# A change to a kernel

A Trainium2 kernel in raw Bass. Each change is traced through the code before it is run; then its result is given, and at the end why.

## The kernel

This version passes the check below. Parts that the changes do not touch are left out, as marked.

~~~python
from contextlib import ExitStack
import numpy as np
import concourse.bass as bass
from concourse import mybir
F32 = mybir.dt.float32
U32 = mybir.dt.uint32
ALU = mybir.AluOpType
ACT = mybir.ActivationFunctionType
AX_X = mybir.AxisListType.X
P = 128
EPS = 1e-5
SELU_SCALE = 1.0507009873554805
SELU_ALPHA = 1.6732632423543772
# ... lines 14 to 19 stand in the diff
    L, _, QKV = wqkv_d.shape
    HD = QKV // 3
    DH = 64
    PAIRS = HD // P
    DF = wf1_d.shape[2]
    FT = DF // P
    E = ewi_d.shape[0]
    KT = S // P
    NT = B * KT
# ... lines 29 to 38 stand in the diff
            return ctx.enter_context(nc.sbuf_tensor(name, shape, dt))
        def ps(name):
            return ctx.enter_context(nc.psum_tensor(name, [P, 512], F32))
# ... lines 42 to 49 stand in the diff
        CE = sb("CE", [P, B])
        CB = sb("CB", [P, B, P])
        WM = sb("WM", [P, 6 * D])
        WQKV = sb("WQKV", [P, QKV])
        WR = sb("WR", [P, HD])
        WO = sb("WO", [P, PAIRS, D])
        WF1 = sb("WF1", [P, DF])
        WF2 = sb("WF2", [P, FT, D])
        BF1 = sb("BF1", [P, FT])
        LN = sb("LN", [P, LNP, D])
        U = sb("U", [P, PAIRS])
        V_ = sb("V_", [P, PAIRS])
        RT = sb("RT", [P, S])
        ident = sb("ident", [P, P])
        Q = sb("Q", [P, 2, 2, S])
        K = sb("K", [P, 2 * PAIRS, S])
        VV = sb("VV", [P, 2, KT, P])
        PR = sb("PR", [P, 4, S])
        PT = sb("PT", [P, 2, 2, KT, S])
        VEC = sb("VEC", [P, PAIRS, S])
        F = sb("F", [P, FT, S])
        Y = sb("Y", [P, KT, D])
        Z = sb("Z", [P, KT, D])
        YT = sb("YT", [P, S])
# ... lines 74 to 80 stand in the diff
        ST = sb("ST", [P, NT, 6])
        MV = sb("MV", [P, NT, 2])
        VE = sb("VE", [P, NT])
        RS = sb("RS", [P, NT])
        HALF = sb("HALF", [P, NT])
# ... lines 86 to 88 left out
        EWO = VEC[:, :, :].rearrange("p a b -> p (a b)").rearrange("p (e f d) -> p e f d", e=E, f=FT)
        HID = PT[:, 0].rearrange("p a b c -> p (a b c)").rearrange("p (s f n) -> p s f n", s=2, f=FT)
        EX = PR
        RL = F
        ACC = Z
        TOP = sb("TOP", [P, KT, 8])
        TIX = sb("TIX", [P, KT, 8], U32)
        TIF = sb("TIF", [P, KT, 8])
        W12 = sb("W12", [P, KT, 2, E])
        WS = sb("WS", [P, KT, 2])
        WG = sb("WG", [P, KT, E])
        IOTA = sb("IOTA", [P, E])
        SB = [ps(f"SB{i}") for i in range(3)]
        TB = [ps(f"TB{i}") for i in range(2)]
        PVB = ps("PVB")
        PJ = [ps(f"PJ{i}") for i in range(2)]
        FB = [SB[0], SB[1], SB[2], PVB]
        ld_x, ld_c, ld_k, ld_moe, ld_ewo = (sem(n) for n in ("ld_x", "ld_c", "ld_k", "ld_moe", "ld_ewo"))
        ld_q = sem("ld_q")
        ld_o = sem("ld_o")
        ident_ok = sem("ident_ok")
        dve_ok = sem("dve_ok")
# ... lines 111 to 126 stand in the diff
            xt = x_d.rearrange("b (t p) d -> p (b t) d", p=P)
            ot = out_d.rearrange("b (t p) d -> p b t d", p=P)
            sp.dma_start(X[:, :].rearrange("p (t d) -> p t d", d=D), xt).then_inc(ld_x, 16)
            sp.dma_start(CT[:, :], c_d).then_inc(ld_c, 16)
            sp.dma_start(WM[:, :], wmod_d).then_inc(ld_c, 16)
            def load_q(l):
                sp.dma_start(WR[:, :], wr_d[l]).then_inc(ld_q, 16)
                sp.dma_start(WQKV[:, :], wqkv_d[l]).then_inc(ld_q, 16)
            def load_o(l):
                sp.dma_start(WO[:, :, :], wo_d[l].rearrange("(a p) d -> p a d", p=P)).then_inc(ld_o, 16)
                sp.dma_start(WF1[:, :], wf1_d[l]).then_inc(ld_o, 16)
                sp.dma_start(WF2[:, :, :], wf2_d[l].rearrange("(a p) d -> p a d", p=P)).then_inc(ld_o, 16)
                sp.dma_start(BF1[:, :], bf1_d[l]).then_inc(ld_o, 16)
                for n, row in enumerate((ln1g_d, ln1b_d, ln2g_d, ln2b_d)):
# ... lines 141 to 162 stand in the diff
                sp.wait_ge(fin_ok, g + 1)
                sp.dma_start(ot[:, g], X[:, g * S:(g + 1) * S].rearrange("p (t d) -> p t d", d=D)).then_inc(st_out, 16)
            sp.wait_ge(st_out, 16 * B)
        @block.gpsimd
        def _(pool):
            nc.gpsimd.memset(ident[:, :], 0.0).then_inc(ident_ok, 1)
            pool.wait_ge(ident_ok, 1)
            nc.gpsimd.affine_select(out=ident[:, :], in_=ident[:, :], compare_op=ALU.not_equal, fill=1.0, base=0,
                                    pattern=[[-1, P]], channel_multiplier=1).then_inc(ident_ok, 1)
            nc.gpsimd.iota(IOTA[:, :], [[1, E]], base=0, channel_multiplier=0,
# ... lines 173 to 175 left out
            def rstd(n, tiles):
                pool.wait_ge(var_ok, n)
                nc.gpsimd.tensor_tensor(RS[:, 0:tiles], VE[:, 0:tiles], HALF[:, 0:tiles], ALU.pow).then_inc(rstd_ok, 1)
            rstd(1, NT)
            with pool.Fori(0, L * B) as it:
                tiles = pool.snap(it * STEPS)
                for t in range(STEPS):
# ... lines 183 to 191 stand in the diff
                    wait_alone(pool, ee_ok, tiles + (j + 1))
                    e = EX[:, j % 4, :]
                    nc.gpsimd.tensor_scalar(e, e, 1.0, -1.0, ALU.min, ALU.add).then_inc(et_ok, 1)
        @block.scalar
        def _(act):
# ... lines 197 to 262 stand in the diff
                    u, f = divmod(j, FT)
                    bias = GBI[:, f:f + 1] if u == 0 else EBI[:, u - 1, f:f + 1]
                    act.wait_ge(e1_ok, tiles + (j + 1))
                    if j >= 4:
                        act.wait_ge(eh_ok, tiles + (j - 3))
                    nc.scalar.activation(EX[:, j % 4, :], FB[j % 4][:, :], ACT.Exp, bias=bias).then_inc(ee_ok, 1)
        @block.vector
        def _(dve):
            v = nc.vector
            def norm_stats(src, tiles, link, n):
                for t in range(tiles):
                    last = v.bn_stats(ST[:, t, :], src[:, t * D:(t + 1) * D])
                link(last)
                for t in range(tiles):
                    last = v.bn_aggr(MV[:, t, :], ST[:, t, :])
                link(last)
                v.tensor_scalar(VE[:, 0:tiles], MV[:, 0:tiles, 1], EPS, None, ALU.add).then_inc(var_ok, 1)
                wait_alone(dve, rstd_ok, n)
            def normalise(dst, src, tiles, link):
                for t in range(tiles):
                    last = v.tensor_scalar(dst[:, t * D:(t + 1) * D], src[:, t * D:(t + 1) * D], MV[:, t, 0:1],
                                           RS[:, t:t + 1], ALU.subtract, ALU.mult)
                link(last)
            def row(ap):
                return ap.unsqueeze(1).to_broadcast([P, KT, D])
            def tk(ap):
                return ap.rearrange("p (t d) -> p t d", d=D)
            def chain(base):
                n = [0]
                def link(ins):
                    n[0] += 1
                    ins.then_inc(dve_ok, 1)
                    if isinstance(base, int):
                        dve.wait_ge(dve_ok, base + n[0])
                    else:
                        wait_alone(dve, dve_ok, base + n[0])
                return link, n
            link, n0 = chain(0)
            dve.wait_ge(exp_c, 1)
            link(v.tensor_scalar(CE[:, :], CE[:, :], 1.0, None, ALU.add))
# ... lines 303 to 309 stand in the diff
                for b in range(B):
                    dve.wait_ge(mod_ok, n * B + b + 1)
                    last = v.tensor_copy(MOD[:, b, :], PJ[b % 2][:, 0:3 * D])
                    last.then_inc(mod_in, 1)
                dve.wait_ge(mod_in, (n + 1) * B)
            def modulated(n, link):
                norm_stats(X, NT, link, n)
                normalise(H, X, NT, link)
                for b in range(B):
                    h = tk(H[:, b * S:(b + 1) * S])
                    last = v.scalar_tensor_tensor(out=h, in0=row(MOD[:, b, D:2 * D]), scalar=1.0, in1=h,
                                                  op0=ALU.add, op1=ALU.mult)
                link(last)
                for b in range(B):
                    h = tk(H[:, b * S:(b + 1) * S])
                    v.tensor_tensor(h, h, row(MOD[:, b, 0:D]), ALU.add).then_inc(norm_ok, 1)
            def take_transposed(n):
                for b in range(B):
                    dve.wait_ge(tr_ok, n * B + b + 1)
                    v.tensor_copy(HT[:, b * S:(b + 1) * S], TB[b % 2][:, :]).then_inc(tr_in, 1)
            def signed_gate(link):
                g = MOD[:, :, 2 * D:3 * D]
                a, s = tk(Y[:, :, :].rearrange("p a b -> p (a b)")), tk(Z[:, :, :].rearrange("p a b -> p (a b)"))
                link(v.scalar_tensor_tensor(out=a, in0=g, scalar=-1.0, in1=g, op0=ALU.mult, op1=ALU.max))
                link(v.tensor_scalar(a, a, 0.25, None, ALU.max))
                link(v.tensor_scalar(s, g, 0.0, 2.0, ALU.is_ge, ALU.mult))
                link(v.scalar_tensor_tensor(out=g, in0=s, scalar=-1.0, in1=a, op0=ALU.add, op1=ALU.mult))
            take_mod(0)
            dve.wait_ge(ld_x, 16)
# ... lines 339 to 355 stand in the diff
                    def take_pt(t):
                        p, r = divmod(t, TPP)
                        h, q = divmod(r, KT)
                        dve.wait_ge(pt_ok, tiles + (t + 1))
                        if p >= 2 and r == 0:
                            dve.wait_ge(pv_ok, it * PAIRS + (p - 1))
                        v.tensor_copy(PT[:, p % 2, h, :, q * P:(q + 1) * P],
                                      TB[t % 2][:, :].rearrange("p (t d) -> p t d", d=P)).then_inc(pt_in, 1)
                    for t in range(STEPS):
                        if t >= 1:
                            reciprocal(t - 1)
                        dve.wait_ge(score_ok, tiles + (t + 1))
                        v.tensor_reduce(NMX[:, t % 8:t % 8 + 1], SB[t % 3][:, :], AX_X, ALU.max, negate=True
# ... lines 369 to 412 stand in the diff
            GLINKS = 8 + UNITS - 1
            with dve.Fori(0, B) as g:
                tiles = dve.snap(g * TILES)
                links = dve.snap(g * GLINKS + before2)
                link, n3 = chain(links)
                def positive(j):
                    u, f = divmod(j, FT)
                    bias = GBI[:, f:f + 1] if u == 0 else EBI[:, u - 1, f:f + 1]
                    dve.wait_ge(ee_ok, tiles + (j + 1))
                    v.tensor_scalar(RL[:, j % 4, :], FB[j % 4][:, :], bias, 0.0, ALU.add, ALU.max).then_inc(er_ok, 1)
                def selu(j):
                    u, f = divmod(j, FT)
# ... lines 425 to 428 left out
                    v.scalar_tensor_tensor(out=HID[:, u % 2, f, :], in0=EX[:, j % 4, :], scalar=SELU_ALPHA,
                                           in1=RL[:, j % 4, :], op0=ALU.mult, op1=ALU.add).then_inc(eh_ok, 1)
                def top2():
                    for t in range(KT):
                        last = v.max(TOP[:, t, :], Y[:, t, :])
                    link(last)
                    for t in range(KT):
                        last = v.max_index(TIX[:, t, :], TOP[:, t, :], Y[:, t, :])
# ... lines 437 to 441 left out
                    for t in range(KT):
                        for k in range(2):
                            last = v.tensor_scalar(W12[:, t, k, :], IOTA[:, :], TIF[:, t, k:k + 1], TOP[:, t, k:k + 1],
# ... lines 445 to 447 left out
                def take_out(u):
                    dve.wait_ge(e2_ok, g * UNITS + (u + 1))
                    bias = GBO[:, :] if u == 0 else EBO[:, u - 1, :]
                    ins = v.scalar_tensor_tensor(out=y, in0=tk(PJ[u % 2][:, :]), scalar=SELU_SCALE, in1=row(bias),
                                                 op0=ALU.mult, op1=ALU.add)
                    ins.then_inc(ey_ok, 1)
# ... lines 454 to 457 left out
                    for t in range(KT):
# ... lines 459 to 461 left out
                        else:
                            last = v.scalar_tensor_tensor(out=ACC[:, t, :], in0=Y[:, t, :], scalar=w,
# ... lines 464 to 476 left out
                v.tensor_tensor(x, x, ACC[:, :, :].rearrange("p a b -> p (a b)"), ALU.add).then_inc(fin_ok, 1)
                assert n3[0] == GLINKS, n3
        @block.tensor
        def _(pe):
            mm = nc.tensor.matmul
            def mod_rows(n):
                for b in range(B):
# ... lines 484 to 486 left out
                    mm(PJ[b % 2][:, 0:3 * D], CB[:, b, :], WM[:, n * 3 * D:(n + 1) * 3 * D], start=True, stop=True
                       ).then_inc(mod_ok, 1)
            def transposes(bank, src, done):
                for t in range(KT):
                    last = nc.tensor.transpose(bank[:, t * P:(t + 1) * P], src[:, t * P:(t + 1) * P], ident[:, :])
                last.then_inc(done, 1)
            def transpose_all(n):
                for b in range(B):
                    pe.wait_ge(norm_ok, n * B + b + 1)
                    if b >= 2:
                        pe.wait_ge(tr_in, n * B + b - 1)
                    transposes(TB[b % 2], H[:, b * S:(b + 1) * S], tr_ok)
            pe.wait_ge(cb_ok, 1)
            pe.wait_ge(ld_c, 32)
# ... lines 501 to 538 stand in the diff
                           ).then_inc(score_ok, 1)
                    def turn(t):
                        pe.wait_ge(prob_ok, tiles + (t + 1))
                        if t >= 2:
                            pe.wait_ge(pt_in, tiles + (t - 1))
# ... lines 544 to 600 stand in the diff
                def hidden(u):
                    for f in range(FT):
                        j = u * FT + f
                        if j >= 4:
                            pe.wait_ge(er_ok, tiles + (j - 3))
                        w = GWI[:, f * P:(f + 1) * P] if u == 0 else EWI[:, u - 1, f * P:(f + 1) * P]
                        mm(FB[j % 4][:, :], w, HT[:, bass.ts(g, S)], start=True, stop=True).then_inc(e1_ok, 1)
                def second(u):
                    pe.wait_ge(eh_ok, tiles + (u + 1) * FT)
                    if u >= 2:
                        pe.wait_ge(ey_ok, g * UNITS + (u - 1))
                    for q in range(KT):
                        for f in range(FT):
                            w = GWO[:, f, :] if u == 0 else EWO[:, u - 1, f, :]
                            last = mm(PJ[u % 2][:, q * P:(q + 1) * P], HID[:, u % 2, f, q * P:(q + 1) * P], w,
                                      start=(f == 0), stop=(f == FT - 1))
                    last.then_inc(e2_ok, 1)
# ... lines 618 to 623 left out
def kernel(**inputs):
# ... lines 625 to 627 left out
    B, S, D = a["L0_attn_x"].shape
    L = a["L0_attn_W_qkv"].shape[0]
    FT = a["L0_attn_b_ff1"].shape[1] // P
    E = a["L0_ffn_exp_bi"].shape[0]
# ... lines 632 to 655 left out
~~~

## The check

Each version is built for the chip and then run in the instruction-level simulator with its race detector on. The run must end, and the outputs must be finite and agree with the reference within bounds. A version can fail by a data race, a semaphore race, a deadlock, NaN or inf, wrong values, a read of memory that it has not written, or a refusal by the build. The simulator fills memory that was never written with NaN and refuses most reads of bytes that still belong to an earlier tile. The race detector takes semaphore waits and drains, with what follows from them, as order. Queue order serves between TensorE's matmuls and transposes, except in the row-tile case below; on another engine it does not order a compute instruction's write after an earlier compute instruction's read, whatever the distance. It also counts as data races, when nothing orders them, two engines on one PSUM bank and 32-partition quadrant, reads included; two matmuls from different row tiles of one tiling mode into one bank and quadrant; and two Pool instructions in which different Q7 cores both read or both write the same 16 partitions, the cores being counted from each operand's start partition. A wait on an engine's compute instruction covers its earlier compute instructions. Most reads of SBUF or PSUM bytes last written under another tensor's name are refused, padding included.

## Change 1, to the kernel above

~~~diff
--- before.py
+++ after.py
@@ -14,6 +14,13 @@
 def wait_alone(engine, signal, value):
     engine.wait_ge(signal, value)
     engine.nop(nofuse=True)
+def places(fills, first_bank):
+    on, found = [0, 0], {}
+    for n, key in enumerate(fills):
+        bank = (n + first_bank) % 2
+        on[bank] += 1
+        found[key] = (n + 1, bank, on[bank])
+    return found, on
 def adaln_block(nc, x_d, wqkv_d, wr_d, wo_d, u_d, v_d, ln1g_d, ln1b_d, wf1_d, bf1_d, wf2_d, bf2_d, ln2g_d, ln2b_d,
                 gwi_d, gbi_d, gwo_d, gbo_d, ewi_d, ebi_d, ewo_d, ebo_d, c_d, wmod_d, rt_d, out_d):
     B, S, D = x_d.shape
@@ -29,10 +36,23 @@
     STEPS = PAIRS * 2 * KT
     QS = DH ** -0.5
     TPP = 2 * KT
-    FILLS = 3 * PAIRS
+    LAST = PAIRS - 1
+    fill_at = {("o", 0): 4, ("h1", 0): 13, ("f2", 0): 23, ("h2", 0): 32}
+    fill_at |= {("f1", f): t for f, t in enumerate((15, 16, 18, 20))}
+    for p in range(PAIRS):
+        fill_at |= {("q", p + 1): p * TPP + 1, ("k", p + 1): p * TPP + 3, ("v", p + 1): p * TPP + 6}
+    fill_at["v", PAIRS] = STEPS
+    at_step = {t: key for key, t in fill_at.items()}
+    Y_AT, Z_AT, HTC_AT, H1_AT, H2_AT = 6, 25, LAST * TPP - 1, 13, 32
+    PROLOGUE, PRO_ON = places([("kr", p) for p in range(PAIRS)] + [("q", 0), ("k", 0), ("v", 0)], 0)
+    BODY, BODY_ON = places(sorted(fill_at, key=fill_at.get), len(PROLOGUE) % 2)
+    END, END_ON = places([("o", 0), ("h1", 0)] + [("f1", f) for f in range(FT)] + [("f2", 0), ("h2", 0)], 0)
+    LAYER_FILLS = len(PROLOGUE) + B * len(BODY)
+    LAYER_ON = [PRO_ON[k] + B * BODY_ON[k] for k in range(2)]
+    assert len(at_step) == len(fill_at) and (L * B) & (L * B - 1) == 0 and B & (B - 1) == 0
     UNITS = E + 1
     LNP = 5
-    LOADS_Q, LOADS_O = 2, 8
+    LOADS_Q, LOADS_O = 2, 9
     ctx = ExitStack()
     with ctx:
         def sb(name, shape, dt=F32):
@@ -42,8 +62,8 @@
         def sem(name):
             return ctx.enter_context(nc.semaphore(name))
         X = sb("X", [P, NT * D])
-        H = sb("H", [P, NT * D])
-        HT = sb("HT", [P, B * S])
+        H = sb("H", [P, (B + 1) * KT * D])
+        HT = sb("HT", [P, (B + 1) * S])
         HTC = sb("HTC", [P, S])
         MOD = sb("MOD", [P, B, 3 * D])
         CT = sb("CT", [P, B])
@@ -74,7 +94,7 @@
         GWI = sb("GWI", [P, DF])
         GWO = sb("GWO", [P, FT, D])
         GBI = sb("GBI", [P, FT])
-        EWI = sb("EWI", [P, E, DF])
+        EWI = K[:, :, :].rearrange("p a b -> p (a b)")[:, 0:E * DF].rearrange("p (e f) -> p e f", e=E)
         EBI = sb("EBI", [P, E, FT])
         GBO = sb("GBO", [P, D])
         EBO = sb("EBO", [P, E, D])
@@ -111,16 +131,22 @@
         var_ok, rstd_ok = sem("var_ok"), sem("rstd_ok")
         exp_c, cb_ok, mod_ok, mod_in = sem("exp_c"), sem("cb_ok"), sem("mod_ok"), sem("mod_in")
         norm_ok, tr_ok, tr_in = sem("norm_ok"), sem("tr_ok"), sem("tr_in")
-        kr_ok, kr_in = sem("kr_ok"), sem("kr_in")
         uv_ok, htc_ok = sem("uv_ok"), sem("htc_ok")
-        proj_ok, proj_in = sem("proj_ok"), sem("proj_in")
+        fill_ok = sem("fill_ok")
+        bank_in = [sem(f"bank{i}_in") for i in range(2)]
         score_ok, max_ok, exp_ok, rec_ok, prob_ok = (sem(n) for n in ("score_ok", "max_ok", "exp_ok", "rec_ok", "prob_ok"))
         pt_ok, pt_in, pv_ok, vec_in = sem("pt_ok"), sem("pt_in"), sem("pv_ok"), sem("vec_in")
-        wo_ok, h1_ok, h1t_ok, h1t_in, ff1_ok, relu_a, relu_d, ff2_ok, h2_ok, h2t_ok, h2t_in = (
-            sem(n) for n in ("wo_ok", "h1_ok", "h1t_ok", "h1t_in", "ff1_ok", "relu_a", "relu_d", "ff2_ok", "h2_ok",
-                             "h2t_ok", "h2t_in"))
+        h1_ok, h2_ok = sem("h1_ok"), sem("h2_ok")
         e1_ok, ee_ok, er_ok, et_ok, eh_ok, e2_ok, ey_ok, fin_ok, st_out = (
             sem(n) for n in ("e1_ok", "ee_ok", "er_ok", "et_ok", "eh_ok", "e2_ok", "ey_ok", "fin_ok", "st_out"))
+        def fills_before(l, b):
+            return l * LAYER_FILLS + b * len(BODY) + len(PROLOGUE)
+        def on_bank_before(k, l, b):
+            return l * LAYER_ON[k] + b * BODY_ON[k] + (PRO_ON[k] + 1)
+        def first_item(it):
+            return it < 1
+        def item_before(it):
+            return ((it + (B - 1)) & (B - 1)) + first_item(it)
         block = ctx.enter_context(nc.Block())
         @block.sync
         def _(sp):
@@ -141,22 +167,23 @@
                     sp.dma_start(LN[:, n, :], row[l].partition_broadcast(P)).then_inc(ld_o, 16)
                 sp.dma_start(LN[:, 4, :], bf2_d[l].partition_broadcast(P)).then_inc(ld_o, 16)
             load_q(0)
-            sp.dma_start(RT[:, :], rt_d).then_inc(ld_k, 16)
+            sp.dma_start(RT[:, :], rt_d).then_inc(ld_o, 16)
             sp.dma_start(U[:, :], u_d).then_inc(ld_k, 16)
             sp.dma_start(V_[:, :], v_d).then_inc(ld_k, 16)
             load_o(0)
             for dst, src in ((GWI[:, :], gwi_d), (GWO[:, :, :], gwo_d.rearrange("(a p) d -> p a d", p=P)),
-                             (GBI[:, :], gbi_d), (EWI[:, :, :], ewi_d.rearrange("e p f -> p e f")),
+                             (GBI[:, :], gbi_d),
                              (EBI[:, :, :], ebi_d), (GBO[:, :], gbo_d.partition_broadcast(P)),
                              (EBO[:, :, :], ebo_d.rearrange("e d -> (e d)").partition_broadcast(P).rearrange("p (e d) -> p e d", e=E))):
                 sp.dma_start(dst, src).then_inc(ld_moe, 16)
             with sp.Fori(1, L) as l:
-                wait_alone(sp, kr_ok, l * PAIRS)
-                wait_alone(sp, proj_ok, l * (B * FILLS))
+                wait_alone(sp, fill_ok, (l - 1) * LAYER_FILLS + (LAYER_FILLS - len(BODY) + BODY["v", PAIRS][0]))
                 load_q(l)
-                wait_alone(sp, h2t_in, l * B)
+                _, k, n = BODY["h2", 0]
+                wait_alone(sp, bank_in[k], on_bank_before(k, l, 0) + n)
                 load_o(l)
-            sp.wait_ge(wo_ok, L * B)
+            sp.wait_ge(fill_ok, L * LAYER_FILLS + END["o", 0][0])
+            sp.dma_start(EWI, ewi_d.rearrange("e p f -> p e f")).then_inc(ld_ewo, 16)
             for e in range(E):
                 sp.dma_start(EWO[:, e], ewo_d[e].rearrange("(a p) d -> p a d", p=P)).then_inc(ld_ewo, 16)
             for g in range(B):
@@ -183,9 +210,13 @@
                     wait_alone(pool, rec_ok, tiles + (t + 1))
                     pr = PR[:, t % 4, :]
                     nc.gpsimd.tensor_scalar(pr, pr, RC[:, t % 8:t % 8 + 1], 1.0, ALU.mult, ALU.mult).then_inc(prob_ok, 1)
-                rstd(it * 2 + 2, KT)
-                rstd(it * 2 + 3, KT)
-            rstd(2 * L * B + 2, NT)
+                    if t == Y_AT + 1:
+                        rstd(it * 2 + 2, KT)
+                    if t == Z_AT + 1:
+                        rstd(it * 2 + 3, KT)
+            rstd(2 * L * B + 2, KT)
+            rstd(2 * L * B + 3, KT)
+            rstd(2 * L * B + 4, NT)
             with pool.Fori(0, B) as g:
                 tiles = pool.snap(g * (UNITS * FT))
                 for j in range(UNITS * FT):
@@ -197,66 +228,71 @@
             act.wait_ge(ld_c, 32)
             nc.scalar.activation(CE[:, :], CT[:, :], ACT.Exp, scale=-1.0).then_inc(exp_c, 1)
             act.wait_ge(uv_ok, 1)
+            def take_q(p, bank):
+                for h in range(2):
+                    src = bank[h * DH:(h + 1) * DH, :]
+                    for r, bias in enumerate((U, V_)):
+                        c = p % PAIRS
+                        last = nc.scalar.activation(Q[r * DH:(r + 1) * DH, p % 2, h, :], src, ACT.Identity, scale=QS,
+                                                    bias=bias[h * DH:(h + 1) * DH, c:c + 1])
+                return last
+            def take_k(p, bank, row):
+                c = p % PAIRS
+                nc.scalar.copy(K[row:row + DH, 2 * c, :], bank[0:DH, :])
+                return nc.scalar.copy(K[row:row + DH, 2 * c + 1, :], bank[DH:P, :])
+            def take_v(p, bank):
+                return nc.scalar.copy(VV[:, p % 2], bank[:, :].rearrange("p (t d) -> p t d", d=P))
+            def take_fill(key, table, fills, slot):
+                kind, p = key
+                n, k, _ = table[key]
+                bank = PJ[k]
+                act.wait_ge(fill_ok, fills + n)
+                if kind == "q":
+                    take_q(p, bank).then_inc(bank_in[k], 1)
+                elif kind == "k":
+                    take_k(p, bank, 0).then_inc(bank_in[k], 1)
+                elif kind == "kr":
+                    take_k(p, bank, DH).then_inc(bank_in[k], 1)
+                elif kind == "v":
+                    take_v(p, bank).then_inc(bank_in[k], 1)
+                elif kind == "h1":
+                    nc.scalar.copy(YT[:, :], bank[:, :]).then_inc(bank_in[k], 1)
+                elif kind == "f1":
+                    nc.scalar.activation(F[:, p, :], bank[:, :], ACT.Relu, bias=BF1[:, p:p + 1]).then_inc(bank_in[k], 1)
+                elif kind == "h2":
+                    nc.scalar.copy(HT[:, bass.ts(slot, S)], bank[:, :]).then_inc(bank_in[k], 1)
+            def on_act(key):
+                return key[0] in ("q", "k", "kr", "v", "h1", "h2") or key[0] == "f1" and key[1] % 2 == 0
             with act.Fori(0, L) as l:
-                for p in range(PAIRS):
-                    act.wait_ge(kr_ok, l * PAIRS + (p + 1))
-                    bank = PJ[p % 2]
-                    nc.scalar.copy(K[DH:P, 2 * p, :], bank[0:DH, :])
-                    nc.scalar.copy(K[DH:P, 2 * p + 1, :], bank[DH:P, :]).then_inc(kr_in, 1)
+                start = act.snap(l * LAYER_FILLS)
+                for key in PROLOGUE:
+                    take_fill(key, PROLOGUE, start, 0)
                 with act.Fori(0, B) as b:
                     it = act.snap(l * B + b)
+                    slot = act.snap(item_before(it))
                     tiles = act.snap(it * STEPS)
-                    fills = act.snap(it * FILLS)
-                    def take_q(p):
-                        act.wait_ge(proj_ok, fills + (3 * p + 1))
-                        bank = PJ[(3 * p) % 2]
-                        for h in range(2):
-                            src = bank[h * DH:(h + 1) * DH, :]
-                            for r, bias in enumerate((U, V_)):
-                                last = nc.scalar.activation(Q[r * DH:(r + 1) * DH, p % 2, h, :], src, ACT.Identity, scale=QS,
-                                                            bias=bias[h * DH:(h + 1) * DH, p:p + 1])
-                        last.then_inc(proj_in, 1)
-                    def take_k(p):
-                        act.wait_ge(proj_ok, fills + (3 * p + 2))
-                        bank = PJ[(3 * p + 1) % 2]
-                        nc.scalar.copy(K[0:DH, 2 * p, :], bank[0:DH, :])
-                        nc.scalar.copy(K[0:DH, 2 * p + 1, :], bank[DH:P, :]).then_inc(proj_in, 1)
-                    def take_v(p):
-                        act.wait_ge(proj_ok, fills + (3 * p + 3))
-                        nc.scalar.copy(VV[:, p % 2], PJ[(3 * p + 2) % 2][:, :].rearrange("p (t d) -> p t d", d=P)
-                                       ).then_inc(proj_in, 1)
+                    fills = act.snap(fills_before(l, b))
                     def take_vec(p):
                         act.wait_ge(pv_ok, it * PAIRS + (p + 1))
                         nc.scalar.copy(VEC[:, p, :], PVB[:, :]).then_inc(vec_in, 1)
-                    take_q(0)
-                    take_k(0)
-                    take_v(0)
                     for t in range(STEPS):
                         act.wait_ge(max_ok, tiles + (t + 1))
                         if t >= 4:
                             act.wait_ge(pt_ok, tiles + (t - 3))
                         nc.scalar.activation(PR[:, t % 4, :], SB[t % 3][:, :], ACT.Exp, bias=NMX[:, t % 8:t % 8 + 1],
                                              accum_out=SUM[:, t % 8:t % 8 + 1]).then_inc(exp_ok, 1)
+                        if t in at_step and on_act(at_step[t]):
+                            take_fill(at_step[t], BODY, fills, slot)
                         p, r = divmod(t, TPP)
-                        if p + 1 < PAIRS:
-                            if r == 1:
-                                take_q(p + 1)
-                            if r == 3:
-                                take_k(p + 1)
-                            if r == 6:
-                                take_v(p + 1)
-                        if r == 6 and p >= 1:
+                        if r == 6 and 1 <= p < LAST:
                             take_vec(p - 1)
-                    take_vec(PAIRS - 1)
-                    act.wait_ge(h1t_ok, it + 1)
-                    nc.scalar.copy(YT[:, :], TB[0][:, :]).then_inc(h1t_in, 1)
-                    act.wait_ge(ld_o, (l + 1) * (16 * 9))
-                    for f in range(0, FT, 2):
-                        act.wait_ge(ff1_ok, it * FT + (f + 1))
-                        nc.scalar.activation(F[:, f, :], FB[f][:, :], ACT.Relu, bias=BF1[:, f:f + 1]).then_inc(relu_a, 1)
-                    act.wait_ge(h2t_ok, it + 1)
-                    nc.scalar.copy(HT[:, bass.ts(b, S)], TB[1][:, :]).then_inc(h2t_in, 1)
-            act.wait_ge(ld_moe, 16 * 7)
+                    take_vec(LAST - 1)
+                    take_fill(("v", PAIRS), BODY, fills, slot)
+                    take_vec(LAST)
+            for key in END:
+                if on_act(key):
+                    take_fill(key, END, L * LAYER_FILLS, B - 1)
+            act.wait_ge(ld_moe, 16 * 6)
             with act.Fori(0, B) as g:
                 tiles = act.snap(g * (UNITS * FT))
                 for j in range(UNITS * FT):
@@ -303,7 +339,7 @@
             link(v.reciprocal(CE[:, :], CE[:, :]))
             link(v.tensor_tensor(CE[:, :], CE[:, :], CT[:, :], ALU.mult))
             v.tensor_copy(CB[:, :, :], CE[:, :].unsqueeze(2).to_broadcast([P, B, P])).then_inc(cb_ok, 1)
-            dve.wait_ge(ld_k, 48)
+            dve.wait_ge(ld_k, 32)
             v.tensor_scalar(U[:, :], U[:, :], QS, None, ALU.mult)
             v.tensor_scalar(V_[:, :], V_[:, :], QS, None, ALU.mult).then_inc(uv_ok, 1)
             def take_mod(n):
@@ -339,17 +375,67 @@
             modulated(1, link)
             take_transposed(0)
             dve.wait_ge(tr_in, B)
+            v.tensor_copy(HTC[:, :], HT[:, 0:S])
+            v.memset(H[:, B * S:(B + 1) * S], 0.0)
+            v.memset(VEC[:, :, :].rearrange("p a b -> p (a b)"), 0.0).then_inc(htc_ok, 1)
+            dve.wait_ge(htc_ok, 1)
+            dve.sem_inc(bank_in[0], 1)
+            dve.sem_inc(bank_in[1], 1)
+            dve.sem_inc(vec_in, 1)
             signed_gate(link)
             before = n0[0]
-            LINKS = 11
+            LINKS = 9
+            y, z = Y[:, :, :].rearrange("p a b -> p (a b)"), Z[:, :, :].rearrange("p a b -> p (a b)")
+            def finish(n, it, slot, link, table, fills):
+                def bank_of(key):
+                    m, k, _ = table[key]
+                    dve.wait_ge(fill_ok, fills + m)
+                    return PJ[k], bank_in[k]
+                if n == 0:
+                    bank, free = bank_of(("o", 0))
+                    v.tensor_tensor(y, bank[:, :], H[:, bass.ts(slot, S)], ALU.add).then_inc(free, 1)
+                    wait_alone(dve, free, bank_total(table, ("o", 0)))
+                elif n in (1, 7):
+                    for t in range(KT):
+                        last = v.bn_stats(ST[:, t, :], (y, z)[n == 7][:, t * D:(t + 1) * D])
+                    link(last)
+                elif n in (2, 8):
+                    for t in range(KT):
+                        last = v.bn_aggr(MV[:, t, :], ST[:, t, :])
+                    link(last)
+                    v.tensor_scalar(VE[:, 0:KT], MV[:, 0:KT, 1], EPS, None, ALU.add).then_inc(var_ok, 1)
+                elif n in (3, 9):
+                    wait_alone(dve, rstd_ok, it * 2 + (2 if n == 3 else 3))
+                    normalise(*((y, y) if n == 3 else (z, z)), KT, link)
+                elif n == 4:
+                    link(v.tensor_tensor(tk(y), tk(y), row(LN[:, 0, :]), ALU.mult))
+                elif n == 5:
+                    v.tensor_tensor(tk(y), tk(y), row(LN[:, 1, :]), ALU.add).then_inc(h1_ok, 1)
+                elif n == 6:
+                    bank, free = bank_of(("f2", 0))
+                    v.tensor_tensor(tk(z), tk(bank[:, :]), row(LN[:, 4, :]), ALU.add).then_inc(free, 1)
+                    wait_alone(dve, free, bank_total(table, ("f2", 0)))
+                elif n == 10:
+                    link(v.tensor_tensor(tk(z), tk(z), row(LN[:, 2, :]), ALU.mult))
+                elif n == 11:
+                    v.tensor_tensor(tk(z), tk(z), row(LN[:, 3, :]), ALU.add).then_inc(h2_ok, 1)
+                elif n == 12:
+                    wait_alone(dve, h2_ok, it + 1)
+                    link(v.tensor_copy(H[:, bass.ts(slot, S)], z))
+            def take_relu(f, table, fills):
+                m, k, _ = table["f1", f]
+                dve.wait_ge(fill_ok, fills + m)
+                v.tensor_scalar(F[:, f, :], PJ[k][:, :], BF1[:, f:f + 1], 0.0, ALU.add, ALU.max).then_inc(bank_in[k], 1)
             with dve.Fori(0, L) as l:
                 with dve.Fori(0, B) as b:
                     it = dve.snap(l * B + b)
+                    slot = dve.snap(item_before(it))
                     tiles = dve.snap(it * STEPS)
+                    fills = dve.snap(fills_before(l, b))
                     links = dve.snap(it * LINKS + before)
                     link, n1 = chain(links)
-                    wait_alone(dve, h2t_in, it)
-                    v.tensor_copy(HTC[:, :], HT[:, bass.ts(b, S)]).then_inc(htc_ok, 1)
+                    def bank_total(table, key):
+                        return on_bank_before(table[key][1], l, b) + table[key][2]
                     def reciprocal(t):
                         dve.wait_ge(exp_ok, tiles + (t + 1))
                         v.reciprocal(RC[:, t % 8:t % 8 + 1], SUM[:, t % 8:t % 8 + 1]).then_inc(rec_ok, 1)
@@ -369,44 +455,45 @@
                                         ).then_inc(max_ok, 1)
                         if t >= 2:
                             take_pt(t - 2)
+                        if Y_AT <= t < Y_AT + 6:
+                            finish(t - Y_AT, it, slot, link, BODY, fills)
+                        if Z_AT <= t < Z_AT + 7:
+                            finish(6 + t - Z_AT, it, slot, link, BODY, fills)
+                        if t in at_step and at_step[t][0] == "f1" and at_step[t][1] % 2:
+                            take_relu(at_step[t][1], BODY, fills)
+                        if t == HTC_AT:
+                            dve.wait_ge(fill_ok, fills + BODY["v", LAST][0])
+                            _, k, _ = BODY["h2", 0]
+                            wait_alone(dve, bank_in[k], bank_total(BODY, ("h2", 0)))
+                            v.tensor_copy(HTC[:, :], HT[:, bass.ts((b + 1) & (B - 1), S)]).then_inc(htc_ok, 1)
                     reciprocal(STEPS - 1)
                     take_pt(STEPS - 2)
                     take_pt(STEPS - 1)
-                    y, z = Y[:, :, :].rearrange("p a b -> p (a b)"), Z[:, :, :].rearrange("p a b -> p (a b)")
-                    dve.wait_ge(wo_ok, it + 1)
-                    link(v.tensor_tensor(y, PJ[0][:, :], H[:, bass.ts(b, S)], ALU.add))
-                    norm_stats(y, KT, link, it * 2 + 2)
-                    normalise(y, y, KT, link)
-                    dve.wait_ge(ld_o, (l + 1) * (16 * 9))
-                    link(v.tensor_tensor(tk(y), tk(y), row(LN[:, 0, :]), ALU.mult))
-                    v.tensor_tensor(tk(y), tk(y), row(LN[:, 1, :]), ALU.add).then_inc(h1_ok, 1)
-                    for f in range(1, FT, 2):
-                        dve.wait_ge(ff1_ok, it * FT + (f + 1))
-                        v.tensor_scalar(F[:, f, :], FB[f][:, :], BF1[:, f:f + 1], 0.0, ALU.add, ALU.max
-                                        ).then_inc(relu_d, 1)
-                    dve.wait_ge(ff2_ok, it + 1)
-                    link(v.tensor_tensor(tk(z), tk(PJ[1][:, :]), row(LN[:, 4, :]), ALU.add))
-                    norm_stats(z, KT, link, it * 2 + 3)
-                    normalise(z, z, KT, link)
-                    link(v.tensor_tensor(tk(z), tk(z), row(LN[:, 2, :]), ALU.mult))
-                    link(v.tensor_tensor(tk(z), tk(z), row(LN[:, 3, :]), ALU.add))
-                    v.tensor_copy(H[:, bass.ts(b, S)], z).then_inc(h2_ok, 1)
                     assert n1[0] == LINKS, n1
-            dve.wait_ge(h2t_in, L * B)
-            link, n2 = chain(L * B * LINKS + before)
+            link, n1 = chain(L * B * LINKS + before)
+            def bank_total(table, key):
+                return L * LAYER_ON[table[key][1]] + table[key][2] + 1
+            for n in range(6):
+                finish(n, L * B, B - 1, link, END, L * LAYER_FILLS)
+            for f in range(1, FT, 2):
+                take_relu(f, END, L * LAYER_FILLS)
+            for n in range(6, 13):
+                finish(n, L * B, B - 1, link, END, L * LAYER_FILLS)
+            link, n2 = chain((L * B + 1) * LINKS + before)
             def add_branch(x, branch, b):
                 link(v.tensor_tensor(branch, branch, row(MOD[:, b, 2 * D:3 * D]), ALU.mult))
                 return v.tensor_tensor(x, x, branch, ALU.add)
+            dve.wait_ge(dve_ok, (L * B + 1) * LINKS + before)
             for b in range(B):
                 last = add_branch(tk(X[:, b * S:(b + 1) * S]), tk(H[:, b * S:(b + 1) * S]), b)
             link(last)
             take_mod(1)
-            modulated(2 * L * B + 2, link)
+            modulated(2 * L * B + 4, link)
             take_transposed(1)
             dve.wait_ge(tr_in, 2 * B)
             signed_gate(link)
-            before2 = L * B * LINKS + before + n2[0]
-            dve.wait_ge(ld_moe, 16 * 7)
+            before2 = (L * B + 1) * LINKS + before + n2[0]
+            dve.wait_ge(ld_moe, 16 * 6)
             dve.wait_ge(ident_ok, 4)
             TILES = UNITS * FT
             y, acc = Y[:, :, :], ACC[:, :, :]
@@ -501,38 +588,73 @@
             mod_rows(0)
             pe.wait_ge(ident_ok, 4)
             transpose_all(0)
-            pe.wait_ge(ld_k, 48)
-            pe.wait_ge(tr_in, B)
+            pe.wait_ge(htc_ok, 1)
+            pe.wait_ge(ld_o, 16)
+            def part(key, table, fills, on_bank, params, done_pairs, first=True, last=True):
+                kind, p = key
+                n, k, m = table[key]
+                bank = PJ[k]
+                if first:
+                    pe.wait_ge(bank_in[k], on_bank[k] + (m - 1))
+                if kind in ("q", "k"):
+                    c = (0 if kind == "q" else HD) + p % PAIRS * P
+                    ins = mm(bank[:, :], WQKV[:, c:c + P], HTC[:, :], start=True, stop=True)
+                elif kind == "v":
+                    c = 2 * HD + p % PAIRS * P
+                    for i in range(KT):
+                        ins = mm(bank[:, i * P:(i + 1) * P], HTC[:, i * P:(i + 1) * P], WQKV[:, c:c + P],
+                                 start=True, stop=True)
+                elif kind == "kr":
+                    ins = mm(bank[:, :], WR[:, p * P:(p + 1) * P], RT[:, :], start=True, stop=True)
+                elif kind in ("o", "f2"):
+                    if kind == "o" and first:
+                        pe.wait_ge(ld_o, params)
+                        pe.wait_ge(vec_in, done_pairs + 1)
+                    if kind == "f2" and first:
+                        last_on = {table["f1", f][1]: table["f1", f][2] for f in range(FT)}
+                        for j, i in last_on.items():
+                            if j != k:
+                                pe.wait_ge(bank_in[j], on_bank[j] + i)
+                    src, w, tiles_k = (VEC, WO, PAIRS) if kind == "o" else (F, WF2, FT)
+                    for q in range(0 if first else KT // 2, KT if last else KT // 2):
+                        for i in range(tiles_k):
+                            ins = mm(bank[:, q * P:(q + 1) * P], src[:, i, q * P:(q + 1) * P], w[:, i, :],
+                                     start=(i == 0), stop=(i == tiles_k - 1))
+                    if not last:
+                        return
+                elif kind in ("h1", "h2"):
+                    src = (Y if kind == "h1" else Z)[:, :, :].rearrange("p a b -> p (a b)")
+                    for i in range(KT):
+                        ins = nc.tensor.transpose(bank[:, i * P:(i + 1) * P], src[:, i * P:(i + 1) * P], ident[:, :])
+                elif kind == "f1":
+                    if p == 0:
+                        _, j, i = table["h1", 0]
+                        pe.wait_ge(bank_in[j], on_bank[j] + i)
+                    ins = mm(bank[:, :], WF1[:, p * P:(p + 1) * P], YT[:, :], start=True, stop=True)
+                ins.then_inc(fill_ok, 1)
             with pe.Fori(0, L) as l:
-                pe.wait_ge(ld_q, (l + 1) * (16 * LOADS_Q))
-                for p in range(PAIRS):
-                    if p >= 2:
-                        pe.wait_ge(kr_in, l * PAIRS + (p - 1))
-                    mm(PJ[p % 2][:, :], WR[:, p * P:(p + 1) * P], RT[:, :], start=True, stop=True).then_inc(kr_ok, 1)
-                wait_alone(pe, kr_in, (l + 1) * PAIRS)
+                fills = pe.snap(l * LAYER_FILLS)
+                on_bank = [pe.snap(l * LAYER_ON[k] + 1) for k in range(2)]
+                wait_alone(pe, ld_q, (l + 1) * (16 * LOADS_Q))
+                for key in PROLOGUE:
+                    part(key, PROLOGUE, fills, on_bank, 0, 0)
                 with pe.Fori(0, B) as b:
                     it = pe.snap(l * B + b)
                     tiles = pe.snap(it * STEPS)
-                    fills = pe.snap(it * FILLS)
+                    fills = pe.snap(fills_before(l, b))
+                    on_bank = [pe.snap(on_bank_before(k, l, b)) for k in range(2)]
                     pairs = pe.snap(it * PAIRS)
-                    pe.wait_ge(htc_ok, it + 1)
-                    def fill(p, part):
-                        n = 3 * p + part
-                        if n >= 2:
-                            pe.wait_ge(proj_in, fills + (n - 1))
-                        bank = PJ[n % 2]
-                        w = WQKV[:, part * HD + p * P:part * HD + (p + 1) * P]
-                        if part < 2:
-                            last = mm(bank[:, :], w, HTC[:, :], start=True, stop=True)
-                        else:
-                            for k in range(KT):
-                                last = mm(bank[:, k * P:(k + 1) * P], HTC[:, k * P:(k + 1) * P], w, start=True, stop=True)
-                        last.then_inc(proj_ok, 1)
+                    params = pe.snap((((it + (B - 1)) >> (B.bit_length() - 1)) + first_item(it)) * (16 * LOADS_O) + 16)
                     def score(t):
                         p, r = divmod(t, TPP)
                         h, q = divmod(r, KT)
-                        if r == 0:
-                            pe.wait_ge(proj_in, fills + (3 * p + 2))
+                        if t == 0:
+                            for k in range(2):
+                                pe.wait_ge(bank_in[k], on_bank[k])
+                        elif r == 0:
+                            for kind in ("q", "k"):
+                                _, j, i = BODY[kind, p]
+                                pe.wait_ge(bank_in[j], on_bank[j] + i)
                         if t >= 3:
                             pe.wait_ge(exp_ok, tiles + (t - 2))
                         mm(SB[t % 3][:, :], Q[:, p % 2, h, q * P:(q + 1) * P], K[:, 2 * p + h, :], start=True, stop=True
@@ -544,57 +666,57 @@
                         transposes(TB[t % 2], PR[:, t % 4, :], pt_ok)
                     def values(p, k):
                         if k == 0:
-                            pe.wait_ge(proj_in, fills + (3 * p + 3))
+                            if p >= 1:
+                                _, j, i = BODY["v", p]
+                                pe.wait_ge(bank_in[j], on_bank[j] + i)
+                                pe.wait_ge(vec_in, pairs + (p + 1))
                             pe.wait_ge(pt_in, tiles + (p + 1) * TPP)
-                            if p >= 1:
-                                pe.wait_ge(vec_in, pairs + p)
                         for h in range(2):
                             last = mm(PVB[h * DH:(h + 1) * DH, :], VV[:, p % 2, k, h * DH:(h + 1) * DH],
                                       PT[:, p % 2, h, k, :], start=(k == 0), stop=(k == KT - 1))
                         if k == KT - 1:
                             last.then_inc(pv_ok, 1)
-                    for part in range(3):
-                        fill(0, part)
                     for t in range(STEPS):
                         p, r = divmod(t, TPP)
                         score(t)
                         if t >= 2:
                             turn(t - 2)
-                        if p + 1 < PAIRS and r in (1, 3, 6):
-                            fill(p + 1, {1: 0, 3: 1, 6: 2}[r])
-                        if p >= 1 and 2 <= r < 2 + KT:
+                        if t in at_step:
+                            key = at_step[t]
+                            if key == ("h1", 0):
+                                pe.wait_ge(h1_ok, it + 1)
+                            if key == ("h2", 0):
+                                pe.wait_ge(h2_ok, it + 1)
+                            if key == ("q", PAIRS):
+                                pe.wait_ge(htc_ok, it + 2)
+                            part(key, BODY, fills, on_bank, params, pairs, last=key[0] not in ("o", "f2"))
+                        elif t - 1 in at_step and at_step[t - 1][0] in ("o", "f2"):
+                            part(at_step[t - 1], BODY, fills, on_bank, params, pairs, first=False)
+                        if 1 <= p < LAST and 2 <= r < 2 + KT:
                             values(p - 1, r - 2)
+                        if p == LAST and r >= TPP - 2:
+                            values(p - 1, r - (TPP - 2))
+                    values(LAST - 1, KT - 2)
                     turn(STEPS - 2)
+                    values(LAST - 1, KT - 1)
+                    part(("v", PAIRS), BODY, fills, on_bank, params, pairs)
                     turn(STEPS - 1)
                     for k in range(KT):
-                        values(PAIRS - 1, k)
-                    pe.wait_ge(vec_in, pairs + PAIRS)
-                    pe.wait_ge(ld_o, (l + 1) * (16 * 9))
-                    for q in range(KT):
-                        for p in range(PAIRS):
-                            last = mm(PJ[0][:, q * P:(q + 1) * P], VEC[:, p, q * P:(q + 1) * P], WO[:, p, :],
-                                      start=(p == 0), stop=(p == PAIRS - 1))
-                    last.then_inc(wo_ok, 1)
-                    pe.wait_ge(h1_ok, it + 1)
-                    transposes(TB[0], Y[:, :, :].rearrange("p a b -> p (a b)"), h1t_ok)
-                    pe.wait_ge(h1t_in, it + 1)
-                    for f in range(FT):
-                        mm(FB[f][:, :], WF1[:, f * P:(f + 1) * P], YT[:, :], start=True, stop=True).then_inc(ff1_ok, 1)
-                    pe.wait_ge(relu_a, (it + 1) * (FT // 2))
-                    pe.wait_ge(relu_d, (it + 1) * (FT // 2))
-                    for q in range(KT):
-                        for f in range(FT):
-                            last = mm(PJ[1][:, q * P:(q + 1) * P], F[:, f, q * P:(q + 1) * P], WF2[:, f, :],
-                                      start=(f == 0), stop=(f == FT - 1))
-                    last.then_inc(ff2_ok, 1)
-                    pe.wait_ge(h2_ok, it + 1)
-                    transposes(TB[1], Z[:, :, :].rearrange("p a b -> p (a b)"), h2t_ok)
-            pe.wait_ge(h2t_in, L * B)
+                        values(LAST, k)
+            on_bank = [L * LAYER_ON[k] + 1 for k in range(2)]
+            for key in END:
+                if key == ("h1", 0):
+                    pe.wait_ge(h1_ok, L * B + 1)
+                if key == ("h2", 0):
+                    pe.wait_ge(h2_ok, L * B + 1)
+                part(key, END, L * LAYER_FILLS, on_bank, L * 16 * LOADS_O + 16, L * B * PAIRS)
+            for k in range(2):
+                pe.wait_ge(bank_in[k], L * LAYER_ON[k] + 1 + END_ON[k])
             mod_rows(1)
             transpose_all(1)
             pe.wait_ge(tr_in, 2 * B)
-            pe.wait_ge(ld_moe, 16 * 7)
-            pe.wait_ge(ld_ewo, 16 * E)
+            pe.wait_ge(ld_moe, 16 * 6)
+            pe.wait_ge(ld_ewo, 16 * (E + 1))
             TILES = UNITS * FT
             with pe.Fori(0, B) as g:
                 tiles = pe.snap(g * TILES)
~~~

### Trace

1. Hunks in order.
- `places`: gives each PJ fill a number, a bank alternating 0/1, and a per-bank count.
- Constants: `fill_at`, PROLOGUE, BODY, END, `LOADS_O` 8 to 9.
- H and HT gain one slot (B+1).
- EWI becomes a view of K.
- The per-stage semaphores are replaced by `fill_ok` and `bank_in[0..1]`; helper counts are added.
- SP: RT moves to `ld_o`, EWI moves to `ld_ewo` after a `fill_ok` wait, reload waits are rewritten.
- Pool: rstd calls move into steps 7 and 26, and two more are added.
- ACT: all evacuations go through `take_fill`.
- DVE: `ld_k` 32, HTC seed, memsets, `sem_inc` seeds, `finish` spread over steps, END tail.
- PE: `part` makes every fill in PJ, and the tail of item it-1 runs inside item it.

2. Sizes. A score fills a [P,512] bank, so S=512, KT=4, TPP=8, D=128, FT=4. `("h2",0)` at 32 must lie below STEPS and collide with nothing, so PAIRS≥5. EWO as a view of VEC and EWI as a view of K suggest PAIRS=8, E=8 (8·512 = E·FT·D), which gives STEPS=64, LAST=7, HTC_AT=55. The shapes are not printed, so this is an inference. PROLOGUE has 11 fills with PRO_ON=[6,5]. BODY has 8+24=32 fills and starts on bank 1, with BODY_ON=[16,16]. Its last fill is on bank 0, so the next item starts on bank 1. LAYER_FILLS is 11+32B. Step numbers 1,3,4,6,9,11,13,14,15,16,17,18,19,20,22,23,25,27,30,32,33 are distinct, so the assert's first condition, `len(at_step) == len(fill_at)`, holds.

3. DMA semaphores. `ld_k` now has U and V_, which is 32. `ld_moe` has six loads, which is 96. `ld_ewo` has E+1. `load_o` issues 4+4+1=9 DMAs, matching `LOADS_O=9`. `ld_o` now also carries RT: RT is issued first, then after U and V_ the nine loads of `load_o(0)`, with no SP wait between them. The total is 160, and `params` for it=0 is (0+1)·144+16=160, which agrees.

4. The new line `pe.wait_ge(ld_o, 16)` stands for "RT landed" ahead of the `kr` matmuls `mm(bank, WR[...], RT[:, :])`. Can anything other than RT bring `ld_o` to 16? Ten DMAs are in flight on it, each `.then_inc(ld_o, 16)`. The Trainium skill, DMA: Bandwidth & Descriptors, states that completion is not FIFO per issuing engine, and that with two DMAs on one semaphore a later one's completions can fill the count. WO, BF1 or any LN row can therefore supply the 16. The other PE waits before `kr` are `htc_ok≥1`, `ld_q≥32`, `bank_in` and `ld_c`, and none descends from RT's completion. The former wait `pe.wait_ge(ld_k, 48)` was the full count and has been removed. The wait at 16 can be met by different increments, and the RT read has no other cover. This holds by construction on every schedule: a semaphore race.

5. Earlier in time: the DVE seed. `tensor_copy(HTC, HT[:,0:S])` follows `tr_in≥B`. The memsets of the spare H slot and VEC end in `htc_ok`, which DVE waits on. The `sem_inc` seeds give `bank_in`=[1,1] and `vec_in`=1. PE's first fill waits `bank_in[0] ≥ 1+0`, met only by the seed, because later increments need a fill. `vec_in≥1` for `o` at it=0 is likewise met by the seed alone. These close. PE reaches `wait_ge(ld_o,16)` straight after `htc_ok`, so nothing in the loops comes before step 4.

6. Bank counting. Fill m on bank k waits for `on_bank[k]+m-1`, meaning all earlier fills on that bank were evacuated. ACT and DVE both increment `bank_in[k]`, but a bank's next fill waits for the previous increment, so the increments are serial. BODY order and banks: q1 b1, k1 b0, o b1, v1 b0, q2 b1, k2 b0, h1 b1, v2 b0, f0 b1, f1 b0, q3 b1, f2 b0, k3 b1, f3 b0, v3 b1, f2-out b0. The `o` fill is finished at t=5 and read by DVE at t=6. q2 at PE t=9 waits on that read, which needs only `score_ok` 7 and `pt_ok` 5. No cycle arises there. For f2-out on bank 0, its own-bank wait covers f1 and f3, and `last_on` waits bank 1 up to f0. All four F slices are covered.

7. `h1_ok`: DVE raises it at t=11 and PE waits at t=13. The Pool rstd at t=7 waits `var_ok`, raised at DVE t=8. DVE t=8 needs `take_pt(6)`, hence `prob_ok` 7, and score 8, which PE issues after turn(5). Pool has done prob 7 (count 8) before it blocks, so this proceeds. The values are `var_ok` n=it·2+2 and +3, with the tail 2LB+2..+4 matching `finish` at it=LB and `modulated(2LB+4)`. LINKS: n=1,2,3,4,7,8,9,10,12 gives nine.

8. Dummy slot, it=0. `item_before(0)=(B-1)+1=B`. VEC=0 and H slot B=0 give y=0, variance 0, rstd from EPS, which is finite. The result goes to H and HT slot B, both written before any read. At it=B the slot is B-1, and `params` uses (2B-1)>>log B =1, giving 160: old-layer weights, as needed. At it=B+1 it is 304. The SP reload waits for h2 of item (l,0), after all uses of the old weights in that item, since n=11 precedes `h2_ok`. These later waits are full counts.

9. K and Q overwrite across items. k8 (c=0) at t=59 overwrites K slots 0,1, last read at scores 0–7, and the fill follows them in PE queue order. q8 writes Q[:,0], read by p=6 until t=55, with the fill at 57. v8 writes VV[:,0], read by values(6), and `part(("v",PAIRS))` follows `values(LAST-1, KT-1)`. The next-layer `kr` copies follow PE fills issued after all scores. At b=B-1 q8/k8/v8 use old weights, but the prologue redoes them from HTC = HT slot 0, written at it=(l,1) as a result of layer l. `load_q(l)` waits for the v8 fill of the last item.

10. HTC at t=55: DVE waits the v7 fill (t=54), the last reader, and q8 waits `htc_ok ≥ it+2`. VEC[:,0] is rewritten at ACT t=14 after `pv_ok`, raised by PE after the `o` matmuls. EWI into K waits for END's `o` fill, which follows all scores and, through the bank waits and `vec_in`, the ACT writes to K. Removing the EWI tensor frees 16 KiB against 4 KiB of growth. The lines between `take_out` and the MoE loop on PE are partly left out.

11. Weighing. The counts, slots and overwrites traced in steps 5–10 close. The one open fault is step 4: `pe.wait_ge(ld_o, 16)` on a semaphore fed by ten unordered DMAs, met before the first `kr` matmul and independent of schedule. The consequent unordered read of RT could be reported as a data race, but the ambiguous wait comes first. The expected outcome is a semaphore race.

Verdict before the run: it fails with a semaphore race (chance of passing: 10 in 100).

### Result

The version passed the check.

## Why change 1 passed

A near version deadlocked:

~~~text
DeadlockException: Deadlock detected!
simulate(): machine quiescent with 20 timeline(s) still parked — deadlock:
  The program has branches, so an instruction said to be still to come may never run.
  Core 0: DVE is stuck at I-1492 (TensorScalarPtr, kernel.py:343): ld_k (Sem102) is 32 and must be >= 48. Everything found on this core that adds to it has run; SP I-59 (DMACopy, kernel.py:172) is the last in program order.
  Core 0: ACT
~~~

From that version to this one:

~~~diff
--- before.py
+++ after.py
@@ -340,5 +340,5 @@
             link(v.tensor_tensor(CE[:, :], CE[:, :], CT[:, :], ALU.mult))
             v.tensor_copy(CB[:, :, :], CE[:, :].unsqueeze(2).to_broadcast([P, B, P])).then_inc(cb_ok, 1)
-            dve.wait_ge(ld_k, 48)
+            dve.wait_ge(ld_k, 32)
             v.tensor_scalar(U[:, :], U[:, :], QS, None, ALU.mult)
             v.tensor_scalar(V_[:, :], V_[:, :], QS, None, ALU.mult).then_inc(uv_ok, 1)
@@ -612,7 +612,8 @@
                         pe.wait_ge(vec_in, done_pairs + 1)
                     if kind == "f2" and first:
-                        for f in range(FT):
-                            _, j, i = table["f1", f]
-                            pe.wait_ge(bank_in[j], on_bank[j] + i)
+                        last_on = {table["f1", f][1]: table["f1", f][2] for f in range(FT)}
+                        for j, i in last_on.items():
+                            if j != k:
+                                pe.wait_ge(bank_in[j], on_bank[j] + i)
                     src, w, tiles_k = (VEC, WO, PAIRS) if kind == "o" else (F, WF2, FT)
                     for q in range(0 if first else KT // 2, KT if last else KT // 2):
~~~

The most exposed place is the move of RT from `ld_k` to `ld_o`. `ld_k` now receives only U and V_, 2·16 = 32. The near version kept `dve.wait_ge(ld_k, 48)`, and its message reads "ld_k (Sem102) is 32 and must be >= 48", with nothing left to add to it. `dve.wait_ge(ld_k, 32)` prevents that deadlock.

The same line likely covers the RT read. `pe.wait_ge(ld_o, 16)` is not a full count, since ten DMAs (160) share `ld_o`. But SP issues RT before U and V_, DVE passes `ld_k` ≥ 32 before it raises `htc_ok`, and `pe.wait_ge(htc_ok, 1)` precedes the `kr` matmuls. The check's rule is that a wait on an engine's compute instruction covers its earlier compute instructions. It says nothing of SP's DMAs, and no message confirms the cover.

What bears on them is the Trainium skill, DMA: Bandwidth & Descriptors. Completion is not FIFO per issuing engine, but each SDMA engine's increment lands only after that engine's earlier writes. On a chip the cover therefore holds if U or V_ uses every engine that RT uses. That is likely for 128-partition tiles, but the shape of `u_d` is not printed. Not run on a chip.

The trace in hindsight. Step 4 went wrong: it listed `htc_ok≥1` among PE's waits and stated "none descends from RT's completion". `htc_ok` was never followed back through DVE to `dve.wait_ge(ld_k, 32)`, whose DMAs U and V_ are issued right after `sp.dma_start(RT[:, :], rt_d)` on the same queue. Step 3 had noted both that order and the count of 32.

Step 4 also assumed that a wait below the full count is reported "on every schedule". It used the DMA page's warning and skipped the same page's rule that an engine's increment follows its earlier writes. Step 11 inherited the error. The partial wait stands in the passing version and was not reported.

One slip in step 6: on its own bank list the third `f1` fill is also on bank 0, so the own-bank wait covers slices 1, 2 and 3. Its conclusion holds. Step 6 also says that the DVE read of the `o` fill at t=6 needs "only" `score_ok` 7 and `pt_ok` 5; it also needs `exp_ok` 6, through `reciprocal(5)`, and the `fill_ok` of that fill. Step 4's list of PE waits leaves out `cb_ok`, `mod_in`, `ident_ok`, `norm_ok` and `tr_in`, and step 1's "all evacuations go through `take_fill`" leaves out `take_vec`, which still copies `PVB`.

To carry over. When a load moves to another semaphore, recount every wait on both semaphores. Before calling a partial-count wait a race, follow the reader's other waits back to see whether one rests on the full count of a DMA issued later on the same queue, and whether that DMA uses the same SDMA engines.
